# A change to a kernel

A Trainium2 kernel in Tile for eight cores. Each change is traced through the code before it is run; then its result is given, and at the end why.

## The inputs

From the reference program:

~~~python
kernel_name = 'mk_prb_d1_jaxref_r4_d62a74'
_drawn_inputs = setup_float32
def setup_float32(seed: int=0):
    np.random.seed(seed)
    _w = jnp.asarray
    def _L0_attn_setup():
        import jax, jax.numpy as jnp
        import numpy as np
        B, N, D = (4, 1024, 256)
        H, F = (16, 64)
        HD = D // H
        EPS_ATTN = 1e-08
        EPS_LN = 1e-05
        def _layernorm(x, gamma, beta):
            mu = jnp.mean(x, axis=-1, keepdims=True)
            var = jnp.var(x, axis=-1, keepdims=True)
            return (x - mu) * jax.lax.rsqrt(var + EPS_LN) * gamma + beta
        key = jax.random.key(0)
        ks = jax.random.split(key, 10)
        def kaiming(k, shape):
            fan_in = shape[1]
            return jax.random.normal(k, shape, jnp.float32) * jnp.sqrt(2.0 / fan_in)
        pm = jax.random.normal(ks[0], (H, HD, F), jnp.float32)
        return {'x': jax.random.normal(ks[1], (B, N, D), jnp.float32), 'proj': pm, 'w_qkv': kaiming(ks[2], (3 * D, D)), 'w_out': kaiming(ks[3], (D, D)), 'b_out': jnp.zeros((D,), jnp.float32), 'gamma': jnp.ones((D,), jnp.float32), 'beta': jnp.zeros((D,), jnp.float32), 'w1': kaiming(ks[4], (4 * D, D)), 'b1': jnp.zeros((4 * D,), jnp.float32), 'w2': kaiming(ks[5], (D, 4 * D)), 'b2': jnp.zeros((D,), jnp.float32)}
    _L0_attn_in = _L0_attn_setup()
    def _L0_ffn_setup():
        import jax, jax.numpy as jnp
        import numpy as np
        LN_EPS = 0.001
        EPS = 1e-05
        QB = 128.0
        def ste_round(x):
            return x + jax.lax.stop_gradient(jnp.round(x) - x)
        key = jax.random.key(0)
        k1, k2 = jax.random.split(key)
        x = jax.random.normal(k1, (4, 2048, 256), dtype=jnp.float32)
        weight = jax.random.normal(k2, (256, 256), dtype=jnp.float32) * 0.02
        ln_gamma = jnp.ones((256,), dtype=jnp.float32)
        ln_beta = jnp.zeros((256,), dtype=jnp.float32)
        return {'x': x, 'weight': weight, 'ln_gamma': ln_gamma, 'ln_beta': ln_beta}
    _L0_ffn_in = _L0_ffn_setup()
    _d = {'L0_attn_x': _L0_attn_in['x'], 'L0_attn_proj': _L0_attn_in['proj'], 'L0_attn_w_qkv': _L0_attn_in['w_qkv'], 'L0_attn_w_out': _L0_attn_in['w_out'], 'L0_attn_b_out': _L0_attn_in['b_out'], 'L0_attn_gamma': _L0_attn_in['gamma'], 'L0_attn_beta': _L0_attn_in['beta'], 'L0_attn_w1': _L0_attn_in['w1'], 'L0_attn_b1': _L0_attn_in['b1'], 'L0_attn_w2': _L0_attn_in['w2'], 'L0_attn_b2': _L0_attn_in['b2'], 'L0_ffn_weight': _L0_ffn_in['weight'], 'L0_ffn_ln_gamma': _L0_ffn_in['ln_gamma'], 'L0_ffn_ln_beta': _L0_ffn_in['ln_beta']}
    _x0 = _d['L0_attn_x']
    _d['L0_attn_x'] = jax.random.normal(jax.random.fold_in(jax.random.key(0), 1), (8, 2048, 256), dtype=_x0.dtype)
    del _x0
    return _d
def setup_float32(seed=0):
    import zlib
    import numpy as np
    out = dict(_drawn_inputs(seed))
    spreads = {'L0_attn_b_out': (0.0, 0.1),
     'L0_attn_gamma': (1.0, 0.2),
     'L0_attn_beta': (0.0, 0.1),
     'L0_attn_b1': (0.0, 0.1),
     'L0_attn_b2': (0.0, 0.1),
     'L0_ffn_ln_gamma': (1.0, 0.6),
     'L0_ffn_ln_beta': (0.0, 0.73)}
    factors = {'L0_attn_proj': 8.607}
    for name, (base, spread) in spreads.items():
        noise = np.random.default_rng([zlib.crc32(name.encode()), seed]).standard_normal(out[name].shape)
        drawn = base * np.exp(spread * noise) if base else spread * noise
        out[name] = jnp.asarray(drawn.astype(out[name].dtype))
    for name, factor in factors.items():
        out[name] = (out[name] * factor).astype(out[name].dtype)
    return out
def setup_inputs():
    return {k: jnp.asarray(v).astype(jnp.bfloat16) for k, v in setup_float32(0).items()}
~~~

## The kernel

This version passes the check below. Parts that the changes do not touch are left out, as marked.

~~~python
import numpy as np
import ml_dtypes
from concourse import bass, mybir
from concourse import libnrt
from concourse.kernels.custom_comms.mesh import tile_mesh_allgather_device
F32 = mybir.dt.float32
BF = mybir.dt.bfloat16
ACT = mybir.ActivationFunctionType
ALU = mybir.AluOpType
AX = mybir.AxisListType
GROUPS = [list(range(8))]
# ... lines 12 to 22 stand in the diff
    for a in range(128):
        arm = libnrt.ArmIdentity(a, n=128)
        src = libnrt.logical_to_physical_core_id(arm.logical, 0, trn_type="TRN2")
        dst = libnrt.logical_to_physical_core_id(arm.logical - arm.logical % 8, 0, trn_type="TRN2")
        routes[arm.logical] = (dst % 8, libnrt.get_dma_mask_from_physical(src, dst))
    with tc.collective(replica_groups=GROUPS, shared_outs=[land[:]], sems=1, alternate_barrier_sems=True) as c:
# ... lines 29 to 38 left out
PEN = {"P": 0.0, "S": 1.0, "V": 1.5, "G": 0.0}
LAT = 0.2
TABLE = 1.28
class Plan:
    def __init__(self, bufs, given):
        self.bufs, self.given = bufs, given
        self.ops, self.names, self.tag_of, self.users = [], {}, {}, {}
    def op(self, name, alts, fn, needs=(), touch=(), tab=None, lag=0.0, bias=0.0, hold=0.0):
        assert name not in self.names, name
        o = dict(name=name, alts=alts, fn=fn, needs=list(needs), touch=list(touch), tab=tab, lag=lag, bias=bias, hold=hold)
        self.names[name] = o
        self.ops.append(o)
        for b, tag in o["touch"]:
            assert self.tag_of.setdefault(b, tag) == tag, b
            self.users.setdefault(b, []).append(name)
    def order(self, preset=()):
# ... lines 55 to 77 left out
        end, eng_of, free = {}, {}, {}
# ... lines 79 to 89 left out
        while pending:
# ... lines 91 to 125 left out
            t, _, n, dur = min((c for c in best[e] if c[0] <= t0 + 0.1), key=lambda c: c[1])
# ... lines 127 to 134 left out
            if o["tab"]:
                table = o["tab"]
            free[e] = t + dur
            end[n], eng_of[n] = t + dur + o["lag"], e
            total = max(total, end[n])
# ... lines 140 to 145 left out
def kernel(tc, ins, outs):
    nc = tc.nc
    V, S, T, G, SP = nc.vector, nc.scalar, nc.tensor, nc.gpsimd, nc.sync
    ENG = {"V": V, "S": S, "P": T, "G": G}
    x = ins["L0_attn_x"]
    out = outs[0]
    NG = 4
    ET = mybir.EngineType
    MANUAL = {ET.PE, ET.Activation, ET.DVE, ET.Pool}
    with (
        tc.sbuf_pool(name="cst", bufs=1) as cst,
        tc.sbuf_pool(name="wk", bufs=2) as wk,
        tc.sbuf_pool(name="sm", bufs=4) as sm,
# ... lines 159 to 168 stand in the diff
        }
        tiles = {}
        plan = Plan({t: k[3] for t, k in KINDS.items()}, {
            "x0": 11.4, "x1": 13.0, "x2": 14.0, "x3": 15.0, "cc": 11.7, "wqkv": 13.7, "pj": 14.5, "rows": 20.0,
            "wf": 21.0, "wout": 22.0, "w1": 24.0, "w2": 26.0, "gam": 28.0, "bb": 30.0})
        op = plan.op
        plan.tag_of.update(wqraw="hT", wraw="hT")
        def get(b):
            if b not in tiles:
                pool, shape, dt, n = KINDS[plan.tag_of[b]]
                tiles[b] = pool.tile(shape, dt, name=plan.tag_of[b], bufs=n)
            return tiles[b]
        def copy(eng, o, i):
# ... lines 182 to 193 stand in the diff
        for g in range(1, NG):
            SP.dma_start(out=xs[:, 4 * g:4 * g + 4, :], in_=xv[:, 4 * g:4 * g + 4, :])
        pj = cst.tile([128, 2, 64], BF, name="pj")
        S.dma_start(out=pj[:], in_=ins["L0_attn_proj"].rearrange("(o h) d f -> (h d) o f", o=2))
        rows = cst.tile([16, 128], BF, name="rows")
# ... lines 199 to 203 left out
        wout = cst.tile([128, 2, 256], BF, name="wout")
        SP.dma_start(out=wout[:], in_=ins["L0_attn_w_out"].rearrange("(o p) c -> p o c", p=128))
        wf = cst.tile([128, 2, 256], BF, name="wf")
# ... lines 207 to 213 left out
        gam_b = cst.tile([128, 256], BF, name="gam_b")
        SP.dma_start(out=gam_b[:], in_=ins["L0_attn_gamma"].rearrange("(o d) -> o d", o=1).broadcast_to([128, 256]))
        bb = cst.tile([128, 3, 256], BF, name="bb")
        for n, name in enumerate(("L0_attn_b_out", "L0_attn_beta", "L0_attn_b2")):
            SP.dma_start(out=bb[:, n, :], in_=ins[name].rearrange("(o d) -> o d", o=1).broadcast_to([128, 256]))
# ... lines 219 to 224 left out
        vx = cst.tile([128, 16, 8, 34], BF, name="vx")
        vflat = vx[:].rearrange("p t c j -> p (t c j)").rearrange("p (n s) -> p n s", s=17)
        G.memset(vflat[:, :, 16:17], 1.0)
        wqkvT = cst.tile([128, 2, 768], BF, name="wqkvT")
        pbd = cst.tile([128, 2, 128], BF, name="pbd")
        cols = cst.tile([128, 16], F32, name="cols")
        betac = cst.tile([128, 2], BF, name="betac")
        wq = cst.tile([128, 2, 256], BF, name="wq")
# ... lines 233 to 235 left out
        xn = cst.tile([128, 16, 256], BF, name="xn")
        mv = cst.tile([128, 16, 2], F32, name="mv")
# ... lines 238 to 241 left out
        xfT = cst.tile([128, 2, 2048], BF, name="xfT")
        amx = cst.tile([128, 4], F32, name="amx")
        kvm = cst.tile([128, 8, 34], BF, name="kvm")
        amine = cst.tile([128, 1], F32, name="amine")
        aall = cst.tile([128, 8, 1], F32, name="aall")
        am2 = cst.tile([128, 1], F32, name="am2")
        am1 = cst.tile([1, 1], F32, name="am1")
        bnd = cst.tile([128, 2], F32, name="bnd")
        woutT = cst.tile([128, 2, 256], BF, name="woutT")
        w2T = cst.tile([128, 8, 256], BF, name="w2T")
# ... lines 252 to 257 stand in the diff
        def rows_of(row):
            return row.unsqueeze(1).broadcast_to([128, 4, 256])
        def transposes(name, blocks, dst, needs, src, evac, w=1024):
            def mm(_):
                t = get(name + ".t")
                for i, b in enumerate(blocks()):
                    T.transpose(t[:, i * 128:(i + 1) * 128], b, ident)
            nb = w // 128
            op(name + ".p", {"P": 0.08 * nb}, mm, needs, [(name + ".t", "tp")] + src[0])
            op(name, evac, lambda e: copy(e, dst(), get(name + ".t")[:, 0:w]), [name + ".p"], [(name + ".t", "tp")] + src[1])
        def tok_blocks(src):
# ... lines 269 to 275 stand in the diff
                        T.transpose(t[:, (2 * k + o) * 128:(2 * k + o + 1) * 128], wqkv[:, o0 + o, k * 128:(k + 1) * 128], ident)
            op(f"wt{n}.p", {"P": 0.43}, mm, ["wqkv", "cc"], [(f"wt{n}", "r"), ("wqraw", "hT")])
            op(f"wt{n}", {"S": 0.48, "V": 0.33},
               lambda e, n=n, base=base: copy(e, wqkvT[:, :, base:base + 256], tiles[f"wt{n}"][:].rearrange("p (k c) -> p k c", k=2)),
               [f"wt{n}.p"], [(f"wt{n}", "r")], bias=1.0)
        def p_first(e):
            for o in range(2):
                V.tensor_tensor(out=pbd[:, o, :].rearrange("p (h f) -> p h f", h=2),
# ... lines 284 to 289 stand in the diff
                def st(e, g=g, j=j):
                    if ("st", g) not in small:
                        small[("st", g)] = sm.tile([128, 4, 6], F32, name="st")
                    V.bn_stats(small[("st", g)][:, j, :], xs[:, 4 * g + j, :])
                op(f"st{g}.{j}", {"V": 0.34}, st, [f"x{g}"])
            def ag(e, g=g, sl=sl):
                for j in range(4):
                    V.bn_aggr(mv[:, 4 * g + j, :], small[("st", g)][:, j, :])
                small[("ve", g)] = sm.tile([128, 4], F32, name="ve")
                V.tensor_scalar(out=small[("ve", g)][:], in0=mv[:, sl, 1], scalar1=1e-5, scalar2=None, op0=ALU.add)
            op(f"ag{g}", {"V": 0.5}, ag, [f"st{g}.{j}" for j in range(4)])
            op(f"pw{g}", {"G": 1.0}, lambda e, g=g, sl=sl: G.tensor_tensor(out=rs[:, sl], in0=small[("ve", g)][:], in1=nhalf[:, 0:4], op=ALU.pow), [f"ag{g}"])
            op(f"nm{g}", {"V": 0.08}, lambda e, sl=sl: V.scalar_tensor_tensor(out=nmr[:, sl], in0=mv[:, sl, 0], scalar=-1.0, in1=rs[:, sl],
                                                                          op0=ALU.mult, op1=ALU.mult), [f"pw{g}"])
            for j in range(4):
                t = 4 * g + j
                op(f"ap{t}", {"V": 0.255}, lambda e, t=t: V.tensor_scalar(out=xn[:, t, :], in0=xs[:, t, :], scalar1=rs[:, t:t + 1], scalar2=nmr[:, t:t + 1],
                                                                         op0=ALU.mult, op1=ALU.add), [f"nm{g}"])
            transposes(f"xT{g}", lambda g=g: tok_blocks(xn[:, 4 * g:4 * g + 4, :]), lambda g=g: flat(get(f"xnT{g}")),
                       [f"ap{4 * g + j}" for j in range(4)], ([], [(f"xnT{g}", "xnT")]), {"V": 0.6, "S": 0.85})
            for nm, base, wn in (("k", 256, 0), ("q", 0, 1)):
                for o in range(2):
                    def mm(_, g=g, nm=nm, o=o, base=base):
                        m = get(f"{nm}h{g}.{o}")
                        for k in range(2):
                            T.matmul(m[:], wqkvT[:, k, base + o * 128:base + (o + 1) * 128], get(f"xnT{g}")[:, k, :], start=(k == 0), stop=(k == 1))
                    op(f"{nm}p{g}.{o}", {"P": 0.55}, mm, [f"xT{g}", f"wt{wn}"], [(f"{nm}h{g}.{o}", "h"), (f"xnT{g}", "xnT")])
                    op(f"{nm}{g}.{o}", {"S": 0.48, "V": 0.6}, lambda e, g=g, nm=nm, o=o: copy(e, get(f"{nm}T{g}")[:, o, :], get(f"{nm}h{g}.{o}")[:]),
                       [f"{nm}p{g}.{o}"], [(f"{nm}h{g}.{o}", "h"), (f"{nm}T{g}", nm + "T")])
            for jj in range(2):
                def mm(_, g=g, jj=jj):
                    m = get(f"vh{g}.{jj}")
                    for j in range(2):
                        for k in range(2):
                            T.matmul(m[:, j * 256:(j + 1) * 256], get(f"xnT{g}")[:, k, (2 * jj + j) * 128:(2 * jj + j + 1) * 128],
                                     wqkvT[:, k, 512:768], start=(k == 0), stop=(k == 1))
                op(f"vp{g}.{jj}", {"P": 0.6}, mm, [f"xT{g}", "wt2"], [(f"vh{g}.{jj}", "h"), (f"xnT{g}", "xnT")])
                t = 4 * g + 2 * jj
# ... lines 328 to 342 stand in the diff
        kv_count = [0]
        for n in range(16):
# ... lines 345 to 363 stand in the diff
                        for o in range(2):
                            for r in range(2):
# ... lines 366 to 377 stand in the diff
            V.tensor_copy(betac[:], t[:, 8:10])
        op("colp", {"P": 0.1}, lambda e: T.transpose(get("colt")[:, 0:16], rows[:, :], ident[0:16, 0:16]), ["rows", "cc"], [("colt", "tp")])
        op("cols", {"V": 0.16}, do_cols, ["colp"], [("colt", "tp")])
        op("wabs", {"V": 0.6}, lambda e: V.tensor_reduce(wabs[:], wf[:].rearrange("p k o -> p (k o)"), AX.X, ALU.add, apply_absolute_value=True), ["wf"])
        op("wbp", {"P": 0.15}, lambda e: T.matmul(get("wbm")[:, 0:1], onesf[:], wabs[:], start=True, stop=True), ["wabs"], [("wbm", "h")])
        def do_wb(e):
            m = get("wbm")
            V.tensor_scalar(out=wb[:, 0:1], in0=m[:, 0:1], scalar1=1.0 / 65536, scalar2=None, op0=ALU.mult)
            V.tensor_scalar(out=wb[:, 1:2], in0=wb[:, 0:1], scalar1=1e-5, scalar2=0.5, op0=ALU.add, op1=ALU.mult)
            V.tensor_scalar(out=wb[:, 2:3], in0=wb[:, 1:2], scalar1=-1.0, scalar2=None, op0=ALU.mult)
            V.tensor_scalar(out=gb[:], in0=cols[:, 12:16], scalar1=wb[:, 0:1], scalar2=None, op0=ALU.mult)
        op("gb", {"V": 0.7}, do_wb, ["wbp", "cols"], [("wbm", "h")])
        def do_wq(e):
            wneg = cst.tile([128, 2, 256], BF, name="wneg")
# ... lines 392 to 395 left out
        for g in range(NG):
            def zs(e, g=g):
                sl = slice(4 * g, 4 * g + 4)
                v2 = sm.tile([128, 4], F32, name="v2")
                G.tensor_tensor(out=v2[:], in0=mv[:, sl, 1], in1=rs[:, sl], op=ALU.mult)
                G.tensor_tensor(out=v2[:], in0=v2[:], in1=rs[:, sl], op=ALU.mult)
                G.tensor_scalar(out=v2[:], in0=v2[:], scalar1=1e-3, scalar2=0.0, op0=ALU.add, op1=ALU.max)
                G.tensor_tensor(out=s2[:, sl], in0=v2[:], in1=nhalf[:, 0:4], op=ALU.pow)
                G.tensor_tensor(out=s2[:, sl], in0=s2[:, sl], in1=rs[:, sl], op=ALU.mult)
                G.tensor_tensor(out=n2[:, sl], in0=s2[:, sl], in1=mv[:, sl, 0], op=ALU.mult)
                G.tensor_scalar(out=n2[:, sl], in0=n2[:, sl], scalar1=-1.0, scalar2=0.0, op0=ALU.mult, op1=ALU.add)
            op(f"zs{g}", {"G": 2.5}, zs, [f"pw{g}"])
            for j in range(4):
                t = 4 * g + j
                op(f"z{t}", {"G": 0.55}, lambda e, t=t: G.tensor_scalar(out=get("z")[:, t, :], in0=xs[:, t, :], scalar1=s2[:, t:t + 1],
                                                                        scalar2=n2[:, t:t + 1], op0=ALU.mult, op1=ALU.add), [f"zs{g}"], [("z", "zx")])
            def mm(_, g=g):
                t = get(f"zt{g}")
                for i, b in enumerate(tok_blocks(get("z")[:, 4 * g:4 * g + 4, :])):
                    T.transpose(t[:, i * 128:(i + 1) * 128], b, ident)
# ... lines 416 to 424 left out
            op(f"am{g}", {"V": 1.14}, lambda e, g=g: V.tensor_reduce(amx[:, g:g + 1], xfT[:, :, g * 512:(g + 1) * 512], AX.XY, ALU.max,
                                                                     apply_absolute_value=True), [f"xf{g}.0", f"xf{g}.1"])
        op("gm", {"V": 0.08}, lambda e: V.tensor_reduce(amine[:], amx[:], AX.X, ALU.max), [f"am{g}" for g in range(NG)])
        op("all", {"G": 1.0}, lambda e: tile_mesh_allgather_device(tc, aall[:], amine[:], "R p f -> S p R f", replica_groups=GROUPS),
           ["gm"], lag=9.0)
        op("g1", {"V": 0.08}, lambda e: V.tensor_reduce(am2[:], aall[:].rearrange("p r o -> p (r o)"), AX.X, ALU.max), ["all"])
        op("g1p", {"P": 0.25}, lambda e: T.transpose(get("gma")[0:1, 0:128], am2[:], identf[:]), ["g1"], [("gma", "h")])
        op("g2", {"V": 0.2}, lambda e: V.tensor_reduce(am1[:], get("gma")[0:1, 0:128], AX.X, ALU.max), ["g1p"], [("gma", "h")])
        op("g2p", {"P": 0.15}, lambda e: T.matmul(get("gmb")[:, 0:1], onesf[0:1, :], am1[:], start=True, stop=True), ["g2"], [("gmb", "h")])
        def bound(e):
            for k, sgn in ((0, 1.0), (1, -1.0)):
                V.tensor_scalar(out=bnd[:, k:k + 1], in0=get("gmb")[:, 0:1], scalar1=sgn * (128.0 - 1e-5) / 128.0, scalar2=None, op0=ALU.mult)
        op("bnd", {"V": 0.14}, bound, ["g2p"], [("gmb", "h")])
        for g in range(NG):
            op(f"cl{g}", {"V": 0.46}, lambda e, g=g: V.tensor_scalar(
                out=xfT[:, :, g * 512:(g + 1) * 512], in0=xfT[:, :, g * 512:(g + 1) * 512],
                scalar1=bnd[:, 0:1], scalar2=bnd[:, 1:2], op0=ALU.min, op1=ALU.max), ["bnd"])
        transposes("woutT", lambda: [wout[:, o, k * 128:(k + 1) * 128] for k in range(2) for o in range(2)],
                   lambda: flat(woutT), ["wout", "cc"], ([], []), {"V": 0.33, "S": 0.48}, 512)
        def w1T():
            return get("w1Tt")[:].rearrange("p a b -> p (a b)")[:, 0:2048].rearrange("p (k o) -> p k o", k=2)
        for k in range(2):
            transposes(f"w1T{k}", lambda k=k: [w1[:, o, k * 128:(k + 1) * 128] for o in range(8)], lambda k=k: w1T()[:, k, :],
                       ["w1", "cc"], ([("wraw", "hT")], [("w1Tt", "hT")]), {"V": 0.6, "S": 0.85})
            op(f"w1g{k}", {"V": 0.4}, lambda e, k=k: V.tensor_scalar(out=w1g[:, k, :], in0=w1T()[:, k, :], scalar1=cols[:, 10 + k:11 + k], scalar2=None,
                                                                     op0=ALU.mult), [f"w1T{k}", "cols"], [("w1Tt", "hT")])
        def mm(_):
            for c in range(8):
                for k in range(2):
                    T.matmul(get("b1m")[:, c:c + 1], w1T()[:, k, c * 128:(c + 1) * 128], betac[:, k:k + 1], start=(k == 0), stop=(k == 1))
        op("b1p", {"P": 0.3}, mm, ["w1T0", "w1T1", "cols"], [("b1m", "h"), ("w1Tt", "hT")])
        op("b1", {"V": 0.08}, lambda e: V.tensor_tensor(out=b1c[:], in0=get("b1m")[:, 0:8], in1=cols[:, 0:8], op=ALU.add), ["b1p"], [("b1m", "h")])
        for i in range(2):
            transposes(f"w2T{i}", lambda i=i: [w2[:, o, k * 128:(k + 1) * 128] for k in range(8) for o in range(2)][8 * i:8 * i + 8],
                       lambda i=i: flat(w2T)[:, i * 1024:(i + 1) * 1024], ["w2", "cc"], ([("wraw", "hT")], []), {"V": 0.6, "S": 0.85})
        op("b2b", {"V": 0.2, "G": 0.6}, lambda e: e.tensor_tensor(out=b2b[:], in0=bb[:, 1, :], in1=bb[:, 2, :], op=ALU.add), ["bb"])
# ... lines 461 to 467 stand in the diff
        for what, g in PHASES:
            batches.append([f"ex{what}{g}.{m}" for m in range(4)] if what == "q" else [f"G{g}.{c}" for c in range(8)])
        before = {}
        for a, b in zip(batches, batches[1:]):
            for n in b:
                before[n] = a
        for g in range(NG):
            for p in range(4):
# ... lines 476 to 483 stand in the diff
        def norm(kind, g, jjs):
            key = (kind, g, tuple(jjs))
            w = 2 * len(jjs)
            tag = f"{kind}{g}.{jjs[0]}{len(jjs)}"
            for i, jj in enumerate(jjs):
                def st(e, i=i, jj=jj):
# ... lines 490 to 497 stand in the diff
                    V.bn_aggr(q["mv"][:, j, :], q["st"][:, j, :])
                q["ve"], q["rs"] = sm.tile([128, 4], F32, name="ve")[:, 0:w], sm.tile([128, 4], F32, name="rs")[:, 0:w]
                V.tensor_scalar(out=q["ve"], in0=q["mv"][:, 0:w, 1], scalar1=1e-5, scalar2=None, op0=ALU.add)
            op("na" + tag, {"V": 0.08 * w + 0.2}, ag, [f"ns{kind}{g}.{jj}" for jj in jjs])
            op("np" + tag, {"G": 0.5 + 0.125 * w}, lambda e: G.tensor_tensor(out=small[key]["rs"], in0=small[key]["ve"], in1=nhalf[:, 0:w], op=ALU.pow), ["na" + tag])
            def nb(e):
                q = small[key]
                q["nb"] = sm.tile([128, 4], F32, name="nb")[:, 0:w]
                V.scalar_tensor_tensor(out=q["nb"], in0=q["mv"][:, 0:w, 0], scalar=-1.0, in1=q["rs"], op0=ALU.mult, op1=ALU.mult)
            op("nn" + tag, {"V": 0.08}, nb, ["np" + tag])
            return key, "nn" + tag
        def scale(e, o, i, q, j):
            if e is S:
                S.activation(o, i, ACT.Identity, bias=q["nb"][:, j:j + 1], scale=q["rs"][:, j:j + 1])
            else:
                V.tensor_scalar(out=o, in0=i, scalar1=q["rs"][:, j:j + 1], scalar2=q["nb"][:, j:j + 1], op0=ALU.mult, op1=ALU.add)
        ov = out.rearrange("r (p t) d -> p r t d", p=128)
        def send(name, t0, nt, stg, c0):
            def fn(e):
                ev = flat(get(f"ev{name}"))[:, 0:nt * 2048].rearrange("p (r f) -> p r f", r=8)
                gather0(tc, ev, flat(get(stg))[:, c0 * 256:(c0 + nt) * 256] if False else get(stg)[:, c0 * 256:(c0 + nt) * 256], lambda: SP.dma_start(
                    out=ov[:, :, t0:t0 + nt, :].rearrange("p r t d -> p r (t d)"), in_=ev[:]))
            return fn
# ... lines 521 to 533 stand in the diff
                                    scalar1=1e-8, scalar2=None, op0=ALU.add)
                def nrm(e, g=g, j=j):
                    V.tensor_tensor(out=get(f"att{g}")[:, j, :].rearrange("p (h d) -> p h d", h=16),
                                    in0=get(f"A{g}.{j}")[:, 0:272].rearrange("p (h s) -> p h s", s=17)[:, :, 0:16],
                                    in1=small[("rz", g, j)][:].broadcast_to([128, 16, 16]), op=ALU.mult)
                op(f"Ad{g}.{j}", {"V": 0.08}, den, [f"Ap{g}.{j}"], [(f"A{g}.{j}", "at")])
                op(f"Ar{g}.{j}", {"V": 0.17}, lambda e, g=g, j=j: V.reciprocal(small[("rz", g, j)][:], small[("rz", g, j)][:]), [f"Ad{g}.{j}"])
                op(f"An{g}.{j}", {"V": 0.34}, nrm, [f"Ar{g}.{j}"], [(f"A{g}.{j}", "at"), (f"att{g}", "att")])
            transposes(f"T1{g}", lambda g=g: tok_blocks(get(f"att{g}")), lambda g=g: flat(get(f"atT{g}")), [f"An{g}.{j}" for j in range(4)],
                       ([(f"att{g}", "att")], [(f"atT{g}", "atT")]), {"V": 0.6, "S": 0.85})
            for jj in range(2):
# ... lines 545 to 560 stand in the diff
            op(f"xa{g}", {"G": 2.07}, lambda e, g=g: e.tensor_tensor(out=get(f"x1b{g}")[:], in0=get(f"x1b{g}")[:], in1=rows_of(b2b[:]), op=ALU.add),
               [f"xg{g}", "b2b"], [(f"x1b{g}", "x1b")])
            transposes(f"T2{g}", lambda g=g: tok_blocks(get(f"xh1{g}")), lambda g=g: flat(get(f"x1T{g}")), xs4,
                       ([(f"xh1{g}", "xh1")], [(f"x1T{g}", "x1T")]), {"V": 0.6, "S": 0.85})
            for c in range(8):
                def mm(_, g=g, c=c):
                    for k in range(2):
                        T.matmul(get(f"h{g}.{c}")[:], w1g[:, k, c * 128:(c + 1) * 128], get(f"x1T{g}")[:, k, :], start=(k == 0), stop=(k == 1))
                op(f"h{g}.{c}", {"P": 0.5}, mm, [f"T2{g}", "w1g0", "w1g1"] + ([f"h{g}.{c - 1}"] if c else []) + (before[f"G{g}.{c}"] if HARD else []),
                   [(f"h{g}.{c}", "h"), (f"x1T{g}", "x1T")])
                op(f"G{g}.{c}", {"S": 0.57}, lambda e, g=g, c=c: S.activation(get(f"hT{g}")[:, c, :], get(f"h{g}.{c}")[:], ACT.Gelu, bias=b1c[:, c:c + 1]),
                   [f"h{g}.{c}", "b1"] + before[f"G{g}.{c}"], [(f"h{g}.{c}", "h"), (f"hT{g}", "hT")], tab="G")
            for jj in range(2):
# ... lines 574 to 585 stand in the diff
                        o = get(f"B{g}.{jj}")[:, j * 256:(j + 1) * 256]
                        T.matmul(o, ident, xs[:, t, :], start=True, stop=False)
                        for k in range(2):
                            T.matmul(o, xfT[:, k, t * 128:(t + 1) * 128], wq[:, k, :], start=False, stop=(k == 1))
                op(f"Bp{g}.{jj}", {"P": 0.85}, mm, [f"cl{g}", "wq", f"xsb{g}"], [(f"B{g}.{jj}", "h")])
                t = 4 * g + 2 * jj
                op(f"B{g}.{jj}", {"S": 0.48, "V": 0.6}, lambda e, g=g, jj=jj, t=t: copy(e, flat(get("xby")[:, t:t + 2, :]), get(f"B{g}.{jj}")[:]),
                   [f"Bp{g}.{jj}"], [(f"B{g}.{jj}", "h"), ("xby", "zx")])
            if g < NG - 1:
# ... lines 595 to 602 stand in the diff
                                                                                   in1=flat(get("xby")[:, 4 * g:4 * g + 4, :]), op=ALU.add),
                   [f"F1{g}", f"B{g}.0", f"B{g}.1"], [(f"u{g}", "x1b"), (f"stg{g}", "stg"), ("xby", "zx")])
                op(f"send{g}", {"G": 1.5}, send(g, 4 * g, 4, f"stg{g}", 0), [f"F2{g}"] + ([f"send{g - 1}"] if g else []),
                   [(f"stg{g}", "stg"), (f"ev{g}", "ev")], lag=8.0, hold=8.0)
            else:
                for jj in range(2):
                    key, end = norm("2", g, (jj,))
                    for j in range(2):
                        def fin(e, g=g, jj=jj, j=j, key=key):
# ... lines 612 to 620 stand in the diff
                                                   in1=get("xby")[:, 4 * g + 2 * jj + j, :], op0=ALU.mult, op1=ALU.add)
                        op(f"W{g}.{jj}{j}", {"V": 0.36}, fin2, [f"U{g}.{jj}{j}", f"np2{g}.{jj}1", f"B{g}.{jj}"],
                           [(f"u{g}.{jj}", "x1b"), (f"stg{g}.{jj}", "stg"), ("xby", "zx")])
                    op(f"send{g}.{jj}", {"G": 1.5}, send(f"{g}.{jj}", 4 * g + 2 * jj, 2, f"stg{g}.{jj}", 0),
                       [f"W{g}.{jj}0", f"W{g}.{jj}1"] + [f"send{g - 1}" if jj == 0 else f"send{g}.0"],
                       [(f"stg{g}.{jj}", "stg"), (f"ev{g}.{jj}", "ev")], lag=8.0, hold=8.0)
        order, total = plan.order(preset=("wqraw", "wraw", "kvp"))
        print("planned", total)
        with tc.manual_schedule(engines=MANUAL):
            for o, e, _ in order:
                o["fn"](ENG[e])
~~~

## The check

Each version is built for the chip and then run in the instruction-level simulator with its race detector on. The run must end, and the outputs must be finite and agree with the reference within bounds. A version can fail by a data race, a semaphore race, a deadlock, NaN or inf, wrong values, a read of memory that it has not written, or a refusal by the build. The simulator fills memory that was never written with NaN and refuses most reads of bytes that still belong to an earlier tile. Tile gives a tile its slot at its first write; tiles of one tag take their slots in the order in which the code first writes them, while other ready work may be reordered; a deadlock over slots is found when the kernel is built.

## Change 1, to the kernel above

~~~diff
--- before.py
+++ after.py
@@ -12,11 +12,12 @@
 def input_shard_spec():
     return {"L0_attn_x": (("core_a", "core_b", "hbm"), None, None)}
 def _consts():
-    c = np.zeros((128, 128 + 128 + 34), np.float32)
+    c = np.zeros((128, 128 + 128 + 38), np.float32)
     p = np.arange(128)
     c[:, 0:128] = np.eye(128)
     c[:, 128:256] = ((p[:, None] // 16) % 2) == (np.arange(128)[None] // 64)
     c[:, 256:290] = (p[:, None] // 64) == (np.arange(34)[None] // 17)
+    c[:, 290:294] = (p[:, None] // 32) == np.arange(4)[None]
     return c.astype(ml_dtypes.bfloat16)
 def gather0(tc, land, piece, store):
     routes = {}
@@ -159,10 +160,9 @@
         tc.psum_pool(name="ps", bufs=1) as ps,
     ):
         KINDS = {
-            "r": (ps, [128, 512], F32, 4), "h": (ps, [128, 512], F32, 2), "at": (ps, [128, 512], F32, 1), "tp": (ps, [128, 1024], BF, 1),
+            "r": (ps, [128, 1024], F32, 2), "h": (ps, [128, 512], F32, 2), "at": (ps, [128, 512], F32, 1), "tp": (ps, [128, 1024], BF, 1),
             "hT": (wk, [128, 8, 512], BF, 2), "zx": (wk, [128, 16, 256], BF, 1), "xnT": (wk, [128, 2, 512], BF, 2),
-            "kT": (wk, [128, 2, 512], BF, 2), "qT": (wk, [128, 2, 512], BF, 4), "xb": (wk, [128, 1024], BF, 2),
-            "e": (wk, [128, 1024], BF, 12), "rl": (wk, [128, 1024], BF, 12),
+            "kT": (wk, [128, 2, 512], BF, 2), "qT": (wk, [128, 2, 512], BF, 4), "e": (wk, [128, 1024], BF, 12), "m": (wk, [128, 1024], BF, 12),
             "att": (wk, [128, 4, 256], BF, 2), "atT": (wk, [128, 2, 512], BF, 2), "xh1": (wk, [128, 4, 256], BF, 2),
             "x1b": (wk, [128, 4, 256], BF, 3), "x1T": (wk, [128, 2, 512], BF, 2), "stg": (wk, [128, 1024], BF, 2),
             "ev": (wk, [128, 8, 1024], BF, 2),
@@ -182,12 +182,13 @@
             (S.copy if eng is S else eng.tensor_copy)(o, i)
         xs = cst.tile([128, 16, 256], BF, name="xs")
         xv = x[0].rearrange("(p t) d -> p t d", p=128)
-        cc = cst.tile([128, 290], BF, name="cc")
+        cc = cst.tile([128, 294], BF, name="cc")
         SP.dma_start(out=xs[:, 0:4, :], in_=xv[:, 0:4, :])
         S.dma_start(out=cc[:], in_=nc.inline_tensor(_consts(), name="kconsts")[:, :])
         ident = cc[:, 0:128]
         maskP = cc[:, 128:256]
         mask34 = cc[:, 256:290]
+        mask4 = cc[:, 290:294]
         wqraw = get("wqraw")
         wqkv = wqraw[:].rearrange("p a b -> p (a b)")[:, 0:1536].rearrange("p (o c) -> p o c", o=6)
         S.dma_start(out=wqkv, in_=ins["L0_attn_w_qkv"].rearrange("(o p) c -> p o c", p=128))
@@ -252,6 +253,10 @@
         w1g = cst.tile([128, 2, 1024], BF, name="w1g")
         b1c = cst.tile([128, 8], F32, name="b1c")
         b2b = cst.tile([128, 256], BF, name="b2b")
+        xvs = cst.tile([128, 2, 272], BF, name="xvs")
+        kts = cst.tile([128, 272], BF, name="kts")
+        pbdT = cst.tile([128, 2, 128], BF, name="pbdT")
+        qlin = cst.tile([128, 2, 4, 34], BF, name="qlin")
         small = {}
         def flat(t):
             return t[:].rearrange("p a b -> p (a b)")
@@ -269,7 +274,7 @@
             return [src[:, j, k * 128:(k + 1) * 128] for k in range(2) for j in range(4)]
         for n, (base, o0) in enumerate(((256, 2), (0, 0), (512, 4))):
             def mm(_, n=n, o0=o0):
-                t = small[("w", n)] = get(f"wt{n}")[:].bitcast(BF)[:, 0:512] if False else ps.tile([128, 512], BF, name="r", bufs=4)
+                t = small[("w", n)] = ps.tile([128, 512], BF, name="r", bufs=2)
                 tiles[f"wt{n}"] = t
                 for k in range(2):
                     for o in range(2):
@@ -284,6 +289,7 @@
                                 in0=pj[:, o, :].unsqueeze(1).broadcast_to([128, 2, 64]),
                                 in1=maskP.rearrange("p (h f) -> p h f", h=2), op=ALU.mult)
         op("pbd", {"V": 0.27}, p_first, ["pj", "cc"])
+        transposes("pbdT", lambda: [pbd[:, o, :] for o in range(2)], lambda: flat(pbdT), ["pbd"], ([], []), {"V": 0.2, "S": 0.3}, 256)
         for g in range(NG):
             sl = slice(4 * g, 4 * g + 4)
             for j in range(4):
@@ -328,15 +334,16 @@
                 op(f"v{g}.{jj}", {"S": 0.48, "V": 0.6}, lambda e, t=t, g=g, jj=jj: copy(
                     e, vflat[:, t * 16:(t + 2) * 16, 0:16], get(f"vh{g}.{jj}")[:].rearrange("p (n s) -> p n s", s=16)),
                     [f"vp{g}.{jj}"], [(f"vh{g}.{jj}", "h")])
-        def elu(n, bias=0.0):
-            for r in range(2):
-                op(f"xb{n}.{r}", {"S": 0.48, "V": 0.6}, lambda e, n=n, r=r: copy(e, get(f"xb{n}")[:, r * 512:(r + 1) * 512], get(f"f{n}.{r}")[:]),
-                   [f"f{n}"], [(f"f{n}.{r}", "r"), (f"xb{n}", "xb")])
-            for nm, alu in (("e", ALU.min), ("rl", ALU.max)):
-                op(f"m{nm}{n}", {"V": 0.34}, lambda e, n=n, nm=nm, alu=alu: V.tensor_scalar(
-                    out=get(f"{nm}{n}")[:], in0=get(f"xb{n}")[:], scalar1=0.0, scalar2=None, op0=alu),
-                    [f"xb{n}.0", f"xb{n}.1"], [(f"xb{n}", "xb"), (f"{nm}{n}", nm)])
-            op(f"ex{n}", {"S": 0.95}, lambda e, n=n: S.activation(get(f"e{n}")[:], get(f"e{n}")[:], ACT.Exp), [f"me{n}"] + after_exp(n), [(f"e{n}", "e")], tab="E", bias=bias)
+        def elu(n):
+            def neg(e, n=n):
+                o, i = get(f"m{n}")[:], get(f"f{n}")[:]
+                if e is S:
+                    S.activation(o, i, ACT.Relu, scale=-1.0)
+                else:
+                    V.tensor_scalar(out=o, in0=i, scalar1=-1.0, scalar2=0.0, op0=ALU.mult, op1=ALU.max)
+            op(f"m{n}", {"S": 0.85, "V": 1.13}, neg, [f"f{n}"], [(f"f{n}", "r"), (f"m{n}", "m")])
+            op(f"ex{n}", {"S": 0.95}, lambda e, n=n: S.activation(get(f"e{n}")[:], get(f"m{n}")[:], ACT.Exp, scale=-1.0), [f"m{n}"] + after_exp(n),
+               [(f"m{n}", "m"), (f"e{n}", "e")], tab="E")
         kvp = ps.tile([128, 512], F32, name="at", bufs=1)
         tiles["kvp"] = kvp
         plan.tag_of["kvp"] = "at"
@@ -345,19 +352,19 @@
             u, i = divmod(n, 2)
             g, jj = divmod(u, 2)
             def mm(_, n=n, i=i, g=g, jj=jj):
-                b = [get(f"fk{n}.{r}") for r in range(2)]
+                b = get(f"fk{n}")
                 for j in range(2):
                     for o in range(2):
                         for r in range(2):
                             c0 = (j * 2 + o) * 128
                             tok = (2 * jj + j) * 128
                             p0 = 64 * i + 32 * r
-                            T.matmul(b[r][:, c0:c0 + 128], get(f"kT{g}")[p0:p0 + 32, o, tok:tok + 128], pbd[p0:p0 + 32, o, :], start=True, stop=True)
-            op(f"fk{n}", {"P": 0.5}, mm, [f"k{g}.0", f"k{g}.1", "pbd"] + ([f"fk{n - 1}"] if n else []), [(f"fk{n}.0", "r"), (f"fk{n}.1", "r"), (f"kT{g}", "kT")])
+                            T.matmul(b[:, r * 512 + c0:r * 512 + c0 + 128], get(f"kT{g}")[p0:p0 + 32, o, tok:tok + 128], pbd[p0:p0 + 32, o, :], start=True, stop=True)
+            op(f"fk{n}", {"P": 0.5}, mm, [f"k{g}.0", f"k{g}.1", "pbd"] + ([f"fk{n - 1}"] if n else []), [(f"fk{n}", "r"), (f"kT{g}", "kT")])
             def after_exp(_):
                 return []
             elu(f"k{n}")
-            for nm, src in (("rl", "mrl"), ("e", "ex")):
+            for nm, src in (("m", "m"), ("e", "ex")):
                 def mm(_, n=n, u=u, i=i, nm=nm):
                     part = get(f"{nm}k{n}")
                     for j in range(2):
@@ -366,12 +373,40 @@
                                 c = o * 4 + 2 * i + r
                                 c0 = r * 512 + (j * 2 + o) * 128
                                 T.matmul(kvp[:, c * 34:(c + 1) * 34], part[:, c0:c0 + 128], vx[:, 2 * u + j, c, :],
-                                         start=(kv_count[0] == 0), stop=(kv_count[0] >= 248), skip_group_check=True)
+                                         start=(kv_count[0] == 0), stop=False, skip_group_check=True)
                                 kv_count[0] += 1
                 op(f"kv{nm}{n}", {"P": 0.25}, mm, [f"{src}k{n}", f"v{g}.{jj}"], [(f"{nm}k{n}", nm), ("kvp", "at")])
         op("kvm", {"V": 0.35}, lambda e: V.tensor_tensor(out=kvm[:], in0=kvp[:, 0:272].rearrange("p (c j) -> p c j", j=34),
                                                         in1=mask34.unsqueeze(1).broadcast_to([128, 8, 34]), op=ALU.mult),
-           [f"kv{nm}{n}" for n in range(16) for nm in ("rl", "e")], [("kvp", "at")])
+           [f"kv{nm}{n}" for n in range(16) for nm in ("m", "e")] + ["kvx"], [("kvp", "at")])
+        for k in range(2):
+            def mm(_, k=k):
+                for t in range(16):
+                    T.matmul(get(f"xv{k}")[:, 0:272], xn[:, t, k * 128:(k + 1) * 128], vx[:, t, :, :].rearrange("p c j -> p (c j)"),
+                             start=(t == 0), stop=(t == 15))
+            op(f"xvp{k}", {"P": 2.2}, mm, [f"v{g}.{jj}" for g in range(NG) for jj in range(2)] + [f"xT{g}.p" for g in range(NG)], [(f"xv{k}", "h")])
+            op(f"xv{k}", {"S": 0.3, "V": 0.36}, lambda e, k=k: copy(e, xvs[:, k, :], get(f"xv{k}")[:, 0:272]), [f"xvp{k}"], [(f"xv{k}", "h")])
+        def mm(_):
+            for o in range(2):
+                for k in range(2):
+                    T.matmul(get("kt")[:, o * 136:(o + 1) * 136], wqkvT[:, k, 256 + o * 128:256 + (o + 1) * 128], xvs[:, k, o * 136:(o + 1) * 136],
+                             start=(k == 0), stop=(k == 1))
+        op("ktp", {"P": 0.4}, mm, ["xv0", "xv1", "wt0"], [("kt", "h")])
+        op("kt", {"S": 0.3, "V": 0.36}, lambda e: copy(e, kts[:], get("kt")[:, 0:272]), ["ktp"], [("kt", "h")])
+        def mm(_):
+            for c in range(8):
+                o, r = divmod(c, 4)
+                T.matmul(kvp[:, c * 34:(c + 1) * 34], pbd[32 * r:32 * r + 32, o, :], kts[32 * r:32 * r + 32, c * 34:(c + 1) * 34],
+                         start=False, stop=True, skip_group_check=True)
+        op("kvx", {"P": 0.4}, mm, ["kt", "pbd"] + [f"kv{nm}{n}" for n in range(16) for nm in ("m", "e")], [("kvp", "at")])
+        def mm(_):
+            for c in range(8):
+                o, r = divmod(c, 4)
+                T.matmul(get("ql")[32 * r:32 * r + 32, o * 34:(o + 1) * 34], pbdT[:, o, 32 * r:32 * r + 32], kvm[:, c, :], start=True, stop=True)
+        op("qlp", {"P": 0.4}, mm, ["kvm", "pbdT"], [("ql", "h")])
+        op("qlin", {"V": 0.36}, lambda e: V.tensor_tensor(
+            out=qlin[:], in0=get("ql")[:, 0:68].rearrange("p (o j) -> p o j", o=2).unsqueeze(2).broadcast_to([128, 2, 4, 34]),
+            in1=mask4.unsqueeze(1).unsqueeze(3).broadcast_to([128, 2, 4, 34]), op=ALU.mult), ["qlp"], [("ql", "h")])
         def do_cols(e):
             t = get("colt")
             V.tensor_copy(cols[:], t[:, 0:16])
@@ -461,7 +496,7 @@
         for g in range(NG):
             sl = slice(4 * g, 4 * g + 4)
             op(f"xnb{g}", {"G": 2.07}, lambda e, sl=sl: e.tensor_tensor(out=xn[:, sl, :], in0=xn[:, sl, :], in1=rows_of(bb[:, 0, :]), op=ALU.add),
-               [f"xT{g}.p", "bb"])
+               [f"xT{g}.p", "xvp0", "xvp1", "bb"])
             op(f"xsb{g}", {"G": 2.07}, lambda e, sl=sl: e.tensor_tensor(out=xs[:, sl, :], in0=xs[:, sl, :], in1=rows_of(bb[:, 1, :]), op=ALU.add),
                [f"z{4 * g + j}" for j in range(4)] + [f"ap{4 * g + j}" for j in range(4)] + ["bb"])
         batches = [[f"exk{n}" for n in range(16)]]
@@ -476,8 +511,8 @@
                 def mm(_, g=g, p=p):
                     for i in range(2):
                         o, r = divmod(2 * p + i, 4)
-                        T.matmul(get(f"fq{g}.{p}.{i}")[:], pbd[32 * r:32 * r + 32, o, :], get(f"qT{g}")[32 * r:32 * r + 32, o, :], start=True, stop=True)
-                op(f"fq{g}.{p}", {"P": 0.6}, mm, [f"q{g}.0", f"q{g}.1", "pbd", f"fq{g}.{p - 1}" if p else f"fq{g - 1}.3" if g else "fk15"], [(f"fq{g}.{p}.0", "r"), (f"fq{g}.{p}.1", "r"), (f"qT{g}", "qT")])
+                        T.matmul(get(f"fq{g}.{p}")[:, i * 512:(i + 1) * 512], pbd[32 * r:32 * r + 32, o, :], get(f"qT{g}")[32 * r:32 * r + 32, o, :], start=True, stop=True)
+                op(f"fq{g}.{p}", {"P": 0.6}, mm, [f"q{g}.0", f"q{g}.1", "pbd", f"fq{g}.{p - 1}" if p else f"fq{g - 1}.3" if g else "fk15"], [(f"fq{g}.{p}", "r"), (f"qT{g}", "qT")])
                 def after_exp(n):
                     return before["ex" + n]
                 elu(f"q{g}.{p}")
@@ -490,8 +525,8 @@
                     if key not in small:
                         small[key] = dict(st=sm.tile([128, 4, 6], F32, name="st"), mv=sm.tile([128, 4, 2], F32, name="mv"))
                     for j in range(2):
-                        V.bn_stats(small[key]["st"][:, 2 * i + j, :], get(f"r{kind}{g}.{jj}")[:, j * 256:(j + 1) * 256])
-                op(f"ns{kind}{g}.{jj}", {"V": 0.68}, st, [f"r{kind}{g}.{jj}"], [(f"r{kind}{g}.{jj}", "r")])
+                        V.bn_stats(small[key]["st"][:, 2 * i + j, :], get(f"r{kind}{g}")[:, jj * 512 + j * 256:jj * 512 + (j + 1) * 256])
+                op(f"ns{kind}{g}.{jj}", {"V": 0.68}, st, [f"r{kind}{g}.{jj}"], [(f"r{kind}{g}", "r")])
             def ag(e):
                 q = small[key]
                 for j in range(w):
@@ -521,13 +556,17 @@
         for g in range(NG):
             for j in range(4):
                 def mm(_, g=g, j=j):
+                    a = get(f"A{g}.{j}")
+                    for o in range(2):
+                        T.matmul(a[:, o * 136:(o + 1) * 136], get(f"qT{g}")[:, o, j * 128:(j + 1) * 128], qlin[:, o, :, :].rearrange("p r j -> p (r j)"),
+                                 start=(o == 0), stop=False, skip_group_check=True)
                     for c in range(8):
                         p, i = divmod(c, 2)
-                        for nm in ("rl", "e"):
-                            T.matmul(get(f"A{g}.{j}")[:, c * 34:(c + 1) * 34], get(f"{nm}q{g}.{p}")[:, i * 512 + j * 128:i * 512 + (j + 1) * 128],
-                                     kvm[:, c, :], start=(nm == "rl"), stop=(nm == "e"))
-                op(f"Ap{g}.{j}", {"P": 0.45}, mm, ["kvm"] + [f"{w}q{g}.{p}" for p in range(4) for w in ("ex", "mrl")],
-                   [(f"A{g}.{j}", "at")] + [(f"{nm}q{g}.{p}", nm) for p in range(4) for nm in ("rl", "e")])
+                        for nm in ("m", "e"):
+                            T.matmul(a[:, c * 34:(c + 1) * 34], get(f"{nm}q{g}.{p}")[:, i * 512 + j * 128:i * 512 + (j + 1) * 128],
+                                     kvm[:, c, :], start=False, stop=(nm == "e"), skip_group_check=True)
+                op(f"Ap{g}.{j}", {"P": 0.6}, mm, ["qlin"] + [f"exq{g}.{p}" for p in range(4)],
+                   [(f"A{g}.{j}", "at"), (f"qT{g}", "qT")] + [(f"{nm}q{g}.{p}", nm) for p in range(4) for nm in ("m", "e")])
                 def den(e, g=g, j=j):
                     small[("rz", g, j)] = sm.tile([128, 16, 1], F32, name="rz")
                     V.tensor_scalar(out=small[("rz", g, j)][:], in0=get(f"A{g}.{j}")[:, 0:272].rearrange("p (h s) -> p h s", s=17)[:, :, 16:17],
@@ -545,16 +584,16 @@
                 def mm(_, g=g, jj=jj):
                     for j in range(2):
                         tok = (2 * jj + j) * 128
-                        o = get(f"r1{g}.{jj}")[:, j * 256:(j + 1) * 256]
+                        o = get(f"r1{g}")[:, jj * 512 + j * 256:jj * 512 + (j + 1) * 256]
                         T.matmul(o, ident, xn[:, 4 * g + 2 * jj + j, :], start=True, stop=False)
                         for k in range(2):
                             T.matmul(o, get(f"atT{g}")[:, k, tok:tok + 128], woutT[:, k, :], start=False, stop=(k == 1))
-                op(f"r1{g}.{jj}", {"P": 0.85}, mm, [f"T1{g}", f"xnb{g}", "woutT"], [(f"r1{g}.{jj}", "r"), (f"atT{g}", "atT")])
+                op(f"r1{g}.{jj}", {"P": 0.85}, mm, [f"T1{g}", f"xnb{g}", "woutT"], [(f"r1{g}", "r"), (f"atT{g}", "atT")])
             key, end = norm("1", g, (0, 1))
             for j in range(4):
                 op(f"X{g}.{j}", {"S": 0.45, "V": 0.36}, lambda e, g=g, j=j, key=key: scale(
-                    e, get(f"xh1{g}")[:, j, :], get(f"r1{g}.{j // 2}")[:, (j % 2) * 256:(j % 2 + 1) * 256], small[key], j),
-                    [end], [(f"r1{g}.{j // 2}", "r"), (f"xh1{g}", "xh1")])
+                    e, get(f"xh1{g}")[:, j, :], get(f"r1{g}")[:, j * 256:(j + 1) * 256], small[key], j),
+                    [end], [(f"r1{g}", "r"), (f"xh1{g}", "xh1")])
             xs4 = [f"X{g}.{j}" for j in range(4)]
             op(f"xg{g}", {"G": 2.07}, lambda e, g=g: e.tensor_tensor(out=get(f"x1b{g}")[:], in0=get(f"xh1{g}")[:], in1=rows_of(gam_b[:]), op=ALU.mult),
                xs4 + ["gam"], [(f"xh1{g}", "xh1"), (f"x1b{g}", "x1b")])
@@ -574,12 +613,12 @@
                 def mm(_, g=g, jj=jj):
                     for j in range(2):
                         tok = (2 * jj + j) * 128
-                        o = get(f"r2{g}.{jj}")[:, j * 256:(j + 1) * 256]
+                        o = get(f"r2{g}")[:, jj * 512 + j * 256:jj * 512 + (j + 1) * 256]
                         for c in range(8):
                             T.matmul(o, get(f"hT{g}")[:, c, tok:tok + 128], w2T[:, c, :], start=(c == 0), stop=False)
                         T.matmul(o, ident, get(f"x1b{g}")[:, 2 * jj + j, :], start=False, stop=True)
                 op(f"r2{g}.{jj}", {"P": 2.2}, mm, [f"G{g}.{c}" for c in range(8)] + [f"xa{g}", "w2T0", "w2T1"],
-                   [(f"r2{g}.{jj}", "r"), (f"hT{g}", "hT"), (f"x1b{g}", "x1b")])
+                   [(f"r2{g}", "r"), (f"hT{g}", "hT"), (f"x1b{g}", "x1b")])
                 def mm(_, g=g, jj=jj):
                     for j in range(2):
                         t = 4 * g + 2 * jj + j
@@ -595,8 +634,8 @@
                 key, end = norm("2", g, (0, 1))
                 for j in range(4):
                     op(f"U{g}.{j}", {"S": 0.45, "V": 0.36}, lambda e, g=g, j=j, key=key: scale(
-                        e, get(f"u{g}")[:, j, :], get(f"r2{g}.{j // 2}")[:, (j % 2) * 256:(j % 2 + 1) * 256], small[key], j),
-                        [end], [(f"r2{g}.{j // 2}", "r"), (f"u{g}", "x1b")])
+                        e, get(f"u{g}")[:, j, :], get(f"r2{g}")[:, j * 256:(j + 1) * 256], small[key], j),
+                        [end], [(f"r2{g}", "r"), (f"u{g}", "x1b")])
                 op(f"F1{g}", {"G": 2.07}, lambda e, g=g: e.tensor_tensor(out=get(f"u{g}")[:], in0=get(f"u{g}")[:], in1=rows_of(gam_b[:]), op=ALU.mult),
                    [f"U{g}.{j}" for j in range(4)], [(f"u{g}", "x1b")])
                 op(f"F2{g}", {"V": 0.6, "G": 2.07}, lambda e, g=g: e.tensor_tensor(out=get(f"stg{g}")[:], in0=flat(get(f"u{g}")),
@@ -612,9 +651,9 @@
                             q = small[key]
                             if "u" not in q:
                                 q["u"] = get(f"u{g}.{jj}")[:].rearrange("p a b -> p (a b)").bitcast(F32).rearrange("p (a b) -> p a b", a=2)
-                            V.scalar_tensor_tensor(out=q["u"][:, j, :], in0=get(f"r2{g}.{jj}")[:, j * 256:(j + 1) * 256], scalar=q["mv"][:, j, 0:1],
+                            V.scalar_tensor_tensor(out=q["u"][:, j, :], in0=get(f"r2{g}")[:, jj * 512 + j * 256:jj * 512 + (j + 1) * 256], scalar=q["mv"][:, j, 0:1],
                                                    in1=gam_b[:], op0=ALU.subtract, op1=ALU.mult)
-                        op(f"U{g}.{jj}{j}", {"V": 0.36}, fin, [f"na2{g}.{jj}1"], [(f"r2{g}.{jj}", "r"), (f"u{g}.{jj}", "x1b")])
+                        op(f"U{g}.{jj}{j}", {"V": 0.36}, fin, [f"na2{g}.{jj}1"], [(f"r2{g}", "r"), (f"u{g}.{jj}", "x1b")])
                         def fin2(e, g=g, jj=jj, j=j, key=key):
                             q = small[key]
                             V.scalar_tensor_tensor(out=get(f"stg{g}.{jj}")[:, j * 256:(j + 1) * 256], in0=q["u"][:, j, :], scalar=q["rs"][:, j:j + 1],
~~~

### Trace

1. The hunks in order.
- `_consts` and `cc` grow from 290 to 294 columns, and `mask4` is new.
- KINDS: `r` goes from four [128,512] F32 slots to two [128,1024]. `xb` and `rl` go, and `m` (12 slots) comes.
- New `cst` tiles: `xvs`, `kts`, `pbdT`, `qlin`.
- The `wt` tile uses `bufs=2`, and `pbdT` gets transposes on tag `tp`.
- `elu` becomes one negated relu into `m`, then Exp with scale -1.
- `fk`, `fq`, `r1` and `r2` write halves of one two-bank tile.
- The `kv` chain ends with `stop=False`. New ops are `xvp`, `xv`, `ktp`, `kt`, `kvx`, `qlp` and `qlin`.
- `xnb` waits on `xvp`. `Ap` gains two linear matmuls.
- The norm readers are reindexed.

2. PSUM space. `r` is 2 slots x 4096 B, which is 4 banks. `h` takes 2, `at` 1 and `tp` 1. The sum is 8 banks of 2 KiB, exactly the limit. The `wt` tile is [128,512] BF in the `r` tag and fits a slot. SBUF: `xb` gives back 2 x 2048 = 4096 B. `xvs` 1088, `kts` 544, `pbdT` 512, `qlin` 544 and `cc` 8 make 2696. Usage falls.

3. Is the algebra the same? The old feature was max(x,0) + exp(min(x,0)). The new one has m = max(-x,0), so max(x,0) = x + m and exp(min(x,0)) = exp(-m). The feature is x + m + e. The x term must therefore be added on the K side (`kvx`) and on the Q side (`qlin`), and both exist.

4. K side. `xvp{k}` sums xn^T vx over t = 0..15, with start at t = 0 and stop at t = 15, into [128,272]. `ktp` for o = 0 takes columns 256..383 of `wqkvT` and `xvs[:, k, 0:136]`, giving rows d of chunk 0 for c = 0..3. For o = 1 it takes columns 384..511 and 136..272. Its two k-steps accumulate before the next start, so the second group's clear does not hurt the finished first. `kvx` for c = 5 gives o = 1, r = 1 and contracts rows 32..63 of `pbd[:, 1]` with columns 170..204 of `kts`. These are the right indices.

5. Does anything overwrite `xn` before `xvp` reads it? `xnb{g}` writes `xn` in place and now lists `"xvp0", "xvp1"`, so the read is emitted first. The ones column of `vx` comes from the memset emitted earlier, and the v copies are all listed as needs. This holds.

6. Q side. `pbdT` holds f on partitions. `qlp` writes `ql[32r:32r+32, o*34:...]` with K = 128 and M = 32, which are column tiles at 0, 32, 64 and 96. The Trainium skill's PSUM page puts different quadrants of one bank outside collision. `start=True` for o = 1 clears bits only in its own quadrant, where o = 0 is already complete. All 128 partitions of columns 0..67 are written before `qlin` reads them. `mask4` at 290..293 picks p // 32 == r, giving a block-diagonal [128,2,4,34]. The operation has one PSUM input and a bf16 SBUF output, which is legal.

7. `Ap`. The o = 0 matmul has start True and clears the bank. The o = 1 matmul, with start False, finds columns 136..271 clear and overwrites. The 16 m and e matmuls then accumulate on set bits. All have K = 128, so there are no row tiles. `qT` has 4 slots for 4 groups and is added to the touch list.

8. `fk` and row tiles. For n = 0, r = 0 uses rows 0..31 into columns 0..511 (bank 0 of the tile), and r = 1 uses rows 32..63 into columns 512..1023 (bank 1). For n = 15, rows 64..95 and 96..127 go to separate banks again. `fq` for p = 1 has r = 2 and 3 in columns 0..511 and 512..1023. Each bank has one row tile, and a slot's next user comes after its evacuation by `m`. The merged tile keeps the separation.

9. `kvx` under the same question: can two row tiles write one bank?
`T.matmul(kvp[:, c * 34:(c + 1) * 34], pbd[32 * r:32 * r + 32, o, :], kts[32 * r:32 * r + 32, ...` 
- c = 0: rows 0..31, columns 0..33.
- c = 1: rows 32..63, columns 34..67.
- c = 2: rows 64..95.
- c = 3: rows 96..127, columns 102..135.
- c = 4: rows 0..31 again.
- c = 7: rows 96..127, columns 238..271.

All eight write 128 partitions of `kvp`, a [128,512] F32 tile that is a single bank. Consecutive instructions always lie on different row tiles. The Trainium skill's tensor engine page says matmuls on distinct row groups run concurrently, starting about 4 ns apart.

10. Does anything order them? They are one loop inside one op on one engine, with no other engine's access and no wait between them. Tile gives two TensorE instructions queue order only, which does not serialize different row tiles. In-order starts do not help, because the streams overlap. The Trainium skill's PSUM page says different row tiles may not access the same bank at the same time. It reports that two such writes to one bank and quadrant raise the collision error at four or more fp32 columns, and here there are 34. Disjoint columns are no defence, since the conflict is per bank and quadrant. This is a PSUM bank conflict, present on every schedule.

11. Does `skip_group_check=True` bear on it? It concerns accumulation groups, and nothing in it orders row tiles. The full-row `kv` matmuls ahead of `kvx` use all rows, so they are not the problem. The conflict is inside `kvx`.

12. `elu` operands. Relu and Exp take an immediate scale of -1. V reads 1024 fp32 elements over two banks, and the skill's advanced page allows one instruction to read several PSUM banks. `m` is written by op `m{n}` before `ex{n}` and `kvm{n}`. In `Ap`, `exq` implies `mq`.

13. Names. `f"kv{nm}{n}"` gives `kvm0`..`kvm15` and `kve0`..`kve15`, which do not clash with `kvm`. The buffer `kt` and the op `kt` live in different dictionaries.

14. `r1` and `r2` halves. jj = 1 starts at column 512 and so in its own bank, and its `start=True` leaves jj = 0's bits alone. `X{g}.3` reads columns 768..1023, which are jj = 1, j = 1. In the last group, `fin` reads jj*512 + j*256, which agrees.

15. Slots. `r1` jj = 0 and jj = 1 need the same predecessors, and each r tile's release needs no second r tile. `xv0`, `xv1`, `kt` and `ql` each leave `h` through one copy. No cycle shows. The planner body is left out, so this rests on the printed needs.

16. Numbers. With x of spread near 50, rounding `m` to bf16 costs what rounding `rl` cost before. Rounding of `ql` and `kts` is small beside a denominator of many positive terms. Wrong values are unlikely from this.

17. Weighing. The build and the slots look sound, and the algebra holds. The fault that is certain from the printed lines is step 10: eight matmuls on four alternating row tiles into the one bank of `kvp` with nothing between them. The forecast is that the check reports a bank conflict at `kvx`. The remaining chance is that the simulator does not model concurrent row tiles, in which case the version would likely pass.

Verdict before the run: it fails with a data race (chance of passing: 30 in 100).

### Result

The version failed with a data race.

~~~text
concourse.bass_interp.WorkerRaceCondition: Worker process crashed during simulation: 1 (exit code 1), 2 (exit code 1), 3 (exit code 1), 4 (exit code 1), 5 (exit code 1), 6 (exit code 1), 7 (exit code 1), 8 (exit code 1)
Worker 1 raised bass_rust.PsumBankConflict: PSUM bank conflict (core 0): PE WRITE(at_175) and the earlier PE WRITE(at_175) both use PSUM bank 0, partitions 0-31, and nothing orders them: the earlier instruction is PE instruction #1093 and engine PE is only synchronized with PE instructions through #932. PSUM collision: two Tensor Engine matmuls from different row tiles (stationary operands at SBUF partitions 0 and 32, tiling mode 32x128) write the same PSUM bank quadrant (partitions 0-127 and 0-127) without ordering. The PE array runs different row tiles of one tiling mode concurrently; on trn [cut]
Prior Instruction I-1039 :  PE Matmult out=[dt.float32@at_175_set:[[512, 128], [1, 34]]] in=[dt.bfloat16@kts_172_set:[[272, 32], [1, 34]], dt.bfloat16@pbd_145_set:[[256, 32], [1, 128]]] start_tensor_calc=False stop_tensor_calc=True tile_size=(32, 128) tile_position=(0, 0) ldweights=False  layer=timed_kernel
Current Instruction I-1040 :  PE Matmult out=[dt.float32@at_175_set+34:[[512, 128], [1, 34]]] in=[dt.bfloat16@kts_172_set+8738:[[272, 32], [1, 34]], dt.bfloat16@pbd_145_set+8192:[[256, 32], [1, 128]]] start_tensor_calc=False stop_tensor_calc=True tile_size=(32, 128) tile_position=(32, 0) ldweights=False  layer=timed_kernel
Prior Instruction Traceback:
File "kernel.py", line 670, in kernel
o["fn"](ENG[e])
File "kernel.py", line 399, in mm
T.matmul(kvp[:, c * 34:(c + 1) * 34], pbd[32 * r:32 * r + 32, o, :], kts[32 * r:32 * r + 32, c * 34:(c + 1) * 34],
~~~

## Trying a fix

Steps 9 and 10 found it: I-1039 and I-1040 are `kvx` for c = 0 and 1, tile positions (0, 0) and (32, 0), both writing `at_175`, bank 0. A repair needs full-row matmuls; masking `kts` with `mask4` keeps each product.

~~~diff
--- before.py
+++ after.py
@@ -393,9 +393,10 @@
                              start=(k == 0), stop=(k == 1))
         op("ktp", {"P": 0.4}, mm, ["xv0", "xv1", "wt0"], [("kt", "h")])
-        op("kt", {"S": 0.3, "V": 0.36}, lambda e: copy(e, kts[:], get("kt")[:, 0:272]), ["ktp"], [("kt", "h")])
+        op("kt", {"V": 0.36}, lambda e: V.tensor_tensor(
+            out=kts[:].rearrange("p (o r j) -> p o r j", o=2, r=4), in0=get("kt")[:, 0:272].rearrange("p (o r j) -> p o r j", o=2, r=4),
+            in1=mask4.unsqueeze(1).unsqueeze(3).broadcast_to([128, 2, 4, 34]), op=ALU.mult), ["ktp", "cc"], [("kt", "h")])
         def mm(_):
-            for c in range(8):
-                o, r = divmod(c, 4)
-                T.matmul(kvp[:, c * 34:(c + 1) * 34], pbd[32 * r:32 * r + 32, o, :], kts[32 * r:32 * r + 32, c * 34:(c + 1) * 34],
+            for o in range(2):
+                T.matmul(kvp[:, o * 136:(o + 1) * 136], pbd[:, o, :], kts[:, o * 136:(o + 1) * 136],
                          start=False, stop=True, skip_group_check=True)
         op("kvx", {"P": 0.4}, mm, ["kt", "pbd"] + [f"kv{nm}{n}" for n in range(16) for nm in ("m", "e")], [("kvp", "at")])
~~~

Both `kvx` matmuls now contract all 128 rows, so they share one row tile and queue order suffices. The mask zeroes rows outside quadrant r, leaving the sums unchanged, with no new tile. Moving `kt` to V alone may shift the planned order and the two `h` slots. Nothing after `kvx` is known to have run, so the linear term in `Ap` and its bf16 rounding could still fail. Passing is the likelier outcome. Chance of passing: 80 in 100.

The patched version passed the check.

The run confirms that the patched `kvx` passes the check, though not on a chip. The patch cures the fault: `kvx` holds no 32-row tiles and the linear term stays. It gives up the S alternative for evacuating `kt`. The try's sentence "A repair needs full-row matmuls" is too strong: an order between the row tiles, or a bank for each, would also do. Masking `pbd` for each r instead of `kts` is another place to mend.

## Why change 1 failed

The deciding rule is the one that step 10 gives, for row tiles of one tiling mode: different row tiles may not write one bank and quadrant at the same time, whatever their columns. A chip would be harmed: with both writes in one bank and quadrant, error 1004 was measured at four or more fp32 columns per matmul. Before the change `kvp` took only full-row matmuls, and the row-tiled `fk` and `fq` put the two row tiles of each op in separate banks, a slot's next user coming after its evacuation, so no such pair met unordered.

The trace in hindsight. The forecast before the change's run was right, for the right cause; steps 9 and 10 decided it.

Two column ranges in step 4 end one too high: the slices 136:272 and 170:204 are columns 136..271 and 170..203; the indexing it checks is right. Step 15 is false in "`xv0`, `xv1`, `kt` and `ql` each leave `h` through one copy": `ql` leaves through the `qlin` `tensor_tensor` multiply by `mask4`; the slot conclusion is unaffected. That step also rested on the left-out planner body; the build did reach simulation, so no slot deadlock arose.

Step 17's doubt, that the simulator might not model concurrent row tiles, is settled: it does. The patched version keeps the relu split, the merged banks and the linear terms, so steps 3 and 16 are supported by its pass. It also ran the four-quadrant `qlp` of step 6 unchanged, and no conflict was reported there.

To carry over. When a change adds matmuls that contract only a slice of the 128 rows, list the row tile, the output bank and the quadrants of those that can be in flight together: two different row tiles of one tiling mode must not write the same bank and quadrant without an explicit order, and disjoint columns of one bank are not enough.
